# A change to a kernel

A Trainium2 kernel in raw Bass. Each change is traced through the code before it is run; then its result is given, and at the end why.

## The inputs

The reference program's inputs, by name, type and shape:

~~~text
L0_attn_x: float32 [4, 512, 256]
L0_attn_wq_codes: float32 [256, 2048]
L0_attn_wq_scales: float32 [8, 2048]
L0_attn_bq: float32 [2048]
L0_attn_wk_codes: float32 [256, 2048]
L0_attn_wk_scales: float32 [8, 2048]
L0_attn_bk: float32 [2048]
L0_attn_wv_codes: float32 [256, 2048]
L0_attn_wv_scales: float32 [8, 2048]
L0_attn_bv: float32 [2048]
L0_attn_wo_codes: float32 [2048, 256]
L0_attn_wo_scales: float32 [64, 256]
L0_attn_bo: float32 [256]
L0_ffn_W: float32 [256, 256]
L0_ffn_gate_w: float32 [8, 256]
L0_ffn_A: float32 [8, 16, 256]
L0_ffn_B: float32 [8, 256, 16]
L0_c: float32 [4, 256]
L0_wmod: float32 [256, 1536]
~~~

## The kernel

This version passes the check below. Parts that the changes do not touch are left out, as marked.

~~~python
import concourse.bass as bass
from concourse import mybir
from contextlib import ExitStack
def kernel_body(
    nc: bass.Bass,
    x: bass.AP,
    wq_codes: bass.AP,
    wq_scales: bass.AP,
    bq: bass.AP,
    wk_codes: bass.AP,
    wk_scales: bass.AP,
    bk: bass.AP,
# ... lines 13 to 25 left out
):
# ... lines 27 to 31 left out
    B, S, D = x.shape
    FEAT = wq_codes.shape[1]
    HD = 128
    P = 128
    PAIRS = FEAT // (2 * HD)
    PW = 2 * HD
    DC = D // P
    QT = S // P
    BLK = D // wq_scales.shape[0]
    NB = P // BLK
    SPB = 2
    SPP = SPB * B
    EXP, RANK = lora_a.shape[0], lora_a.shape[1]
    ER = EXP * RANK
    O = ffn_w.shape[0]
# ... lines 47 to 50 left out
    NT = B * QT
    SCORE_SCALE = float(HD) ** -0.5
    assert D == 256 and S == 512 and ER == P and B == 4
    with ExitStack() as ctx:
        def sb(name, shape, dt=f32):
            return ctx.enter_context(nc.sbuf_tensor(name, shape, dt))
        def sem(name):
            return ctx.enter_context(nc.semaphore(name))
        ident = sb("ident", [P, P])
        x_nat = sb("x_nat", [P, NT, D])
        hT_hi = sb("hT_hi", [P, DC, B * S], f32r)
        hT_lo = sb("hT_lo", [P, DC, B * S], f32r)
        hT32 = sb("hT32", [P, 2, S])
        z = sb("z", [P, 2, QT, D])
        y_acc = sb("y_acc", [P, NT, D])
        wmod_1 = y_acc[:, 0:(GA - SA) * P * DC // D].rearrange("p t d -> p (t d)").rearrange("p (c n) -> p c n", c=DC)
        w_hi = {m: sb(f"w{m}_hi", [P, 2, PW], f32r) for m in "qkvo"}
        w_lo = {m: sb(f"w{m}_lo", [P, 2, PW], f32r) for m in "qkvo"}
# ... lines 69 to 71 left out
        codes, scales = staged(0), staged(1)
        w32 = scales
        q_hi, q_lo = sb("q_hi", [P, S], f32r), sb("q_lo", [P, S], f32r)
        k_hi, k_lo = sb("k_hi", [P, S], f32r), sb("k_lo", [P, S], f32r)
        v_hi = sb("v_hi", [P, 2, QT, PW], f32r)
        v_lo = sb("v_lo", [P, 2, QT, PW], f32r)
        v32 = sb("v32", [P, 2, 2, PW])
        prob = sb("prob", [P, QT, S])
        G = P // 32
        pB = sb("pB", [P, 2, G, QT, QT, 32])
# ... lines 82 to 87 stand in the diff
        inv_sum = sb("inv_sum", [P, 4, QT])
        bv_wo = sb("bv_wo", [P, 2, D])
# ... lines 90 to 92 left out
        NH = FEAT // P
        VECS = 3 * NH + DC
        c_raw = sb("c_raw", [B * DC, P])
        vec_raw = sb("vec_raw", [VECS, P])
        vecT = sb("vecT", [P, VECS])
        bias = vecT[:, 0:3 * NH].rearrange("p (n h) -> p n h", n=3)
# ... lines 99 to 105 left out
        mv = sb("mv", [P, B, QT, 2])
        rstd = sb("rstd", [P, B, QT])
        var_eps = sb("var_eps", [P, B, QT])
        shift = var_eps
# ... lines 110 to 126 left out
        b_gb = [stage[:, 4 + b // 2, (b % 2) * O:(b % 2 + 1) * O] for b in range(B)]
# ... lines 128 to 133 stand in the diff
        iota8 = sb("iota8", [P, GT, EXP])
# ... lines 135 to 142 left out
        score_ps = [bank(f"score{i}") for i in range(QT)]
# ... lines 144 to 149 stand in the diff
            sem(n) for n in ("ld_c", "c_tr", "ld_vec", "vec_tr", "vec_ok", "ld_wmod", "ld_wmod2", "ld_ffn"))
        ld_x_first, ld_b = sem("ld_x_first"), sem("ld_b")
        ld_x = [sem(f"ld_x{b}") for b in range(B)]
        ld_w = {m: sem(f"ld_w{m}") for m in "qkvo"}
        c_exped, silu_step, mod_mm, mod_ok = (sem(n) for n in ("c_exped", "silu_step", "mod_mm", "mod_ok"))
        mod2_mm, guard_step, guard_ok, gbb_mm, gbb_ok = (
# ... lines 156 to 162 stand in the diff
        bias_ok = sem("bias_ok")
        ffn_tr, ffn_ev = sem("ffn_tr"), sem("ffn_ev")
        ln_step, ln_var, ln_rstd, z_ok = (sem(n) for n in ("ln_step", "ln_var", "ln_rstd", "z_ok"))
        h_tr, h_ev, h_hi, h_lo = (sem(n) for n in ("h_tr", "h_ev", "h_hi", "h_lo"))
        w_prod = {m: sem(f"w{m}_prod") for m in "qkvo"}
        wq_scaled = sem("wq_scaled")
        w_hi_ok = {m: sem(f"w{m}_hi_ok") for m in "qkvo"}
        w_ok = {m: sem(f"w{m}_ok") for m in "qkvo"}
        q_mm, q_hi_ok, q_ok = sem("q_mm"), sem("q_hi_ok"), sem("q_ok")
        k_mm, k_hi_ok, k_ok = sem("k_mm"), sem("k_hi_ok"), sem("k_ok")
        v_mm, v_ok, v_hi_ok, v_lo_ok = sem("v_mm"), sem("v_ok"), sem("v_hi_ok"), sem("v_lo_ok")
        s_mm, max_ok, exp_ok, inv_ok = (sem(n) for n in ("s_mm", "max_ok", "exp_ok", "inv_ok"))
        pB_ok, p_hi_ok, p_lo_ok = sem("pB_ok"), sem("p_hi_ok"), sem("p_lo_ok")
        p_land = [sem("p_land_even"), sem("p_land_odd")]
        o_mm, o_hi_ok, o_ok = sem("o_mm"), sem("o_hi_ok"), sem("o_ok")
        y_zero, y_mm, y_ok = sem("y_zero"), sem("y_mm"), sem("y_ok")
        yg_ok = [sem(f"yg_ok{b}") for b in range(B)]
        x1_ok, z2_tr, z2_ev = (sem(n) for n in ("x1_ok", "z2_tr", "z2_ev"))
        ag_mm, router_step, margin_ok, e2_ok, f_mm = (sem(n) for n in ("ag_mm", "router_step", "margin_ok", "e2_ok", "f_mm"))
        ag_ev, wmat_ok, wg_ok = sem("ag_ev"), sem("wmat_ok"), [sem(f"wg_ok{b}") for b in range(B)]
        hw_ok, hw_tr, hwT_ok, res_ok, stored = (sem(n) for n in ("hw_ok", "hw_tr", "hwT_ok", "res_ok", "stored"))
        mod_cols = wmod.rearrange("(c p) n -> p c n", p=P)
        CODES = dict(q=wq_codes, k=wk_codes, v=wv_codes, o=wo_codes)
        SCALES = dict(q=wq_scales, k=wk_scales, v=wv_scales, o=wo_scales)
        LDW = 16 * 3
        INPUT_AT = {1: 2, 3: 3}
        INPUT_BANKS = {0: score_ps[2:4], 1: o_ps, 2: o_ps, 3: (o_ps[0], ky_ps)}
# ... lines 190 to 198 left out
        def landed(p, s):
            return MOVED * (SPP // 2) * p + MOVED * (s // 2 + 1)
        def flat(v):
            return v.rearrange("p i k q -> p (i k q)")
        def turned(par, kt):
            return pT32[:, par, :, :, kt, :].rearrange("p a i q -> p i a q")
# ... lines 205 to 219 left out
        def split(t, kt):
            return t[:, kt].rearrange("p (i a q) -> p i a q", i=QT, a=G)
        block = ctx.enter_context(nc.Block())
        @block.sync
        def _(sp):
# ... lines 225 to 227 left out
            sp.dma_start(x_nat[:, 2:QT], first[:, 2:QT]).then_inc(ld_x[0], 16)
            sp.dma_start(wmod_1, mod_cols[:, :, 0:GA * P]).then_inc(ld_wmod, 16)
# ... lines 230 to 247 stand in the diff
            pair(0, first=True)
            with sp.Fori(1, PAIRS - 1) as p:
# ... lines 250 to 257 left out
        def _(pool):
# ... lines 259 to 268 left out
            def inverse_std(i):
# ... lines 270 to 275 left out
                if i >= B and i < 2 * B - 1:
                    pool.wait_ge(ln_rstd, i + 1)
                    pool.wait_ge(neg_ok, i - B + 1)
                    pool.tensor_tensor(shift[:, i % B], rstd[:, i % B], mv[:, i % B, :, 0], ALU.mult).then_inc(shift_ok, 1)
# ... lines 280 to 286 stand in the diff
                    cut, done = (slice(None), slice(None), slice(None)), p
                elif m == "o":
                    cut, done = (slice(None), j, slice(None)), 2 * p + j
                else:
                    cut, done = (slice(None), slice(None), slice(j * HD, (j + 1) * HD)), 2 * p + j
                pool.wait_ge(w_prod[m], p + 1)
# ... lines 293 to 308 stand in the diff
            def input_lo(b):
                for c in range(DC):
                    pool.wait_ge(h_hi, DC * b + c + 1)
                    pool.tensor_tensor(hT_lo[:, c, tokens(b)], hT32[:, c], hT_hi[:, c, tokens(b)].bitcast(f32),
                                       ALU.subtract).then_inc(h_lo, 1)
# ... lines 314 to 318 left out
            def prob_low(n, par, kts=range(QT)):
                for kt in kts:
# ... lines 321 to 326 stand in the diff
                pool.wait_ge(ga_ok, 2)
                pool.tensor_tensor(y_acc[:, b * QT:(b + 1) * QT], y_acc[:, b * QT:(b + 1) * QT],
                                   ga_row[:, b:b + 1].to_broadcast([P, QT, D]), ALU.mult).then_inc(yg_ok[b], 1)
# ... lines 330 to 338 left out
            def times_gb(b):
                pool.wait_ge(ffn_ev, 2)
                pool.wait_ge(gbb_ok, b // 2 + 1)
                pool.tensor_tensor(w_gb[b], wT[:, :, :], gb_row[:, b:b + 1].to_broadcast([P, DC, O]), ALU.mult).then_inc(wg_ok[b], 1)
                pool.tensor_tensor(b_gb[b], bT[:, :], gb_row[:, b], ALU.mult).then_inc(wg_ok[b], 1)
# ... lines 344 to 351 stand in the diff
                        normalise(3)
                    if first and s - 1 in INPUT_AT:
                        input_lo(INPUT_AT[s - 1])
# ... lines 355 to 360 stand in the diff
                        if not first:
                            pool.wait_ge(y_mm, DC * (n - 2))
                        parts("o", p, s - 1)
                    elif not last:
# ... lines 365 to 369 left out
                        elif s > 5:
# ... lines 371 to 375 left out
                            parts("q", p + 1, s - 6)
# ... lines 377 to 394 stand in the diff
                        pool.wait_ge(mod2_mm, 1)
# ... lines 396 to 402 stand in the diff
            pair(0, first=True)
            with pool.Fori(1, PAIRS - 1) as p:
# ... lines 405 to 407 left out
            def weighted_rows(b):
                g = (0, 0, 0, 1)[b]
                pool.wait_ge(wmat_ok, g + 1)
                rows = lora[b].rearrange("p t (e r) -> p (t e) r", e=EXP)
# ... lines 412 to 433 stand in the diff
                           bias=1.0).then_inc(mod_ok, 1)
            act.wait_ge(mod_ok, 2)
            def input_high(b, c, bank):
                act.wait_ge(h_tr, DC * b + c + 1)
                if b:
                    act.wait_ge(h_lo, DC * (b - 1) + c + 1)
                act.activation(hT32[:, c], bank[:, :], ACT.Identity, bias=modT[:, SA + c, b:b + 1],
                               scale=modT[:, CA + c, b:b + 1]).then_inc(h_ev, 1)
# ... lines 442 to 452 left out
            def v_out(count, par, half, bank=qv_ps):
                act.wait_ge(v_mm, count)
                ps = bank[:, :].rearrange("p (t f) -> p t f", t=2)
                act.activation(v_hi[:, par, 2 * half:2 * half + 2, :], ps, ACT.Copy).then_inc(v_hi_ok, 1)
# ... lines 457 to 479 stand in the diff
                act.activation(h2T[b][:, c], bank[:, :], ACT.Identity, bias=modT[:, SB + c, b:b + 1],
                               scale=modT[:, CB + c, b:b + 1]).then_inc(z2_ev, 1)
            def lora_out(b):
                if b == 0:
                    act.wait_ge(v_lo_ok, SPP * PAIRS)
                for u in range(2):
                    act.wait_ge(ag_mm, 2 * b + u + 1)
                    t = b * QT + 2 * u
                    act.activation(lora[b][:, 2 * u:2 * u + 2], ag_view(u)[:, :, 0:ER], ACT.Copy).then_inc(ag_ev, 1)
                    act.activation(logit[:, t:t + 2], ag_view(u)[:, :, ER:ER + EXP], ACT.Copy).then_inc(ag_ev, 1)
            q_high(1, 0)
            k_high(1, 0)
            def pair(p, first=False, last=False):
                for s in range(SPP):
# ... lines 494 to 521 left out
                    if last and s == 4:
# ... lines 523 to 525 left out
                        act.activation(agT[:, :, :], ky_ps[:, 0:DC * (ER + EXP)].rearrange("p (c o) -> p c o", c=DC),
# ... lines 527 to 532 stand in the diff
                    for i in range(QT):
# ... lines 534 to 540 left out
                    if first and s - 1 in INPUT_AT:
# ... lines 542 to 566 stand in the diff
                        act.wait_ge(bias_ok, p + 2)
# ... lines 568 to 595 left out
            def weighted_lora_out(b):
                act.wait_ge(hw_tr, b + 1)
                act.activation(hwT[b], hwT_bank(b)[:, :], ACT.Copy).then_inc(hwT_ok, 1)
# ... lines 599 to 612 stand in the diff
            odds(0)
# ... lines 614 to 619 left out
        def _(dve):
# ... lines 621 to 641 left out
            def statistics(b):
                for t in range(QT):
                    row_statistics(b, t)
                variances(b)
            def normalise(i):
# ... lines 647 to 654 stand in the diff
            def input_lo(b, c):
                dve.wait_ge(h_hi, DC * b + c + 1)
                dve.tensor_tensor(hT_lo[:, c, tokens(b)], hT32[:, c], hT_hi[:, c, tokens(b)].bitcast(f32),
                                  ALU.subtract).then_inc(h_lo, 1)
# ... lines 659 to 669 left out
            for t in range(QT):
                if t % 2 == 0:
# ... lines 672 to 691 stand in the diff
            def q_low(count, head):
# ... lines 693 to 695 left out
            def k_low(count, head):
# ... lines 697 to 705 stand in the diff
                if not first:
                    dve.wait_ge(bv_ok, 2 * p)
                for j in range(2):
                    bv_j = bias[:, 2, bass.ds(2 * p + j, 1)]
                    if first:
                        dve.tensor_scalar(bv_wo[:, j], w32["o"][:, j], bv_j, None, ALU.mult).then_inc(bv_ok, 1)
# ... lines 712 to 732 stand in the diff
                    h = 2 * p + s
# ... lines 734 to 738 left out
            def gate(b):
                dve.wait_ge(ga_ok, 2)
                dve.wait_ge(y_ok, QT * (SPP * (PAIRS - 1) + SPB * (b + 1)))
                dve.tensor_tensor(y_acc[:, b * QT:(b + 1) * QT], y_acc[:, b * QT:(b + 1) * QT],
                                  ga_row[:, b:b + 1].to_broadcast([P, QT, D]), ALU.mult).then_inc(yg_ok[b], 1)
# ... lines 744 to 758 stand in the diff
                    n = SPP * p + s
# ... lines 760 to 765 left out
                    def inverse():
                        dve.wait_ge(exp_ok, QT * (n + 1))
                        dve.reciprocal(inv_sum[:, s % 4], row_sum[:, s % 2]).then_inc(inv_ok, 1)
                    def turn(i):
                        dve.wait_ge(exp_ok, QT * n + i + 1)
                        if i == 0 and not early:
                            dve.wait_ge(p_land[s % 2], landed(p, s - 2))
                        if i == QT - 1 and not early:
                            dve.wait_ge(p_lo_ok, QT * (n - 1))
                        dve.transpose(pB[:, s % 2, :, i].rearrange("p g k q -> p k g q"),
                                      prob[:, i].rearrange("p (k g q) -> p k g q", k=QT, g=G)).then_inc(pB_ok, 1)
                    made = INPUT_AT[s - 1] if first and s - 1 in INPUT_AT else None
                    maximum(0)
# ... lines 779 to 794 stand in the diff
                    if not end:
                        q_low(n + 2, head_slice(p, s + 1))
                    if s == 1:
# ... lines 798 to 810 stand in the diff
                        y_add(n - 2, batch_of(s - 2), (s - 2) % 4, first and s % 2 == 0)
# ... lines 812 to 855 left out
            def residual(b):
                for i in range(2 * b, 2 * b + 2):
                    dve.wait_ge(f_mm, i + 1)
                    dve.tensor_tensor(x_nat[:, 2 * i:2 * i + 2], f_banks[i][:, :].rearrange("p (t d) -> p t d", t=2),
# ... lines 860 to 873 stand in the diff
            dve.wait_ge(z2_tr, DC * 2)
# ... lines 875 to 881 left out
        def _(pe):
            def three(dst, a, b_, first, last):
                (a_hi, a_lo), (b_hi, b_lo) = a, b_
                pe.matmul(dst, a_hi, b_hi, start=first, stop=False)
                pe.matmul(dst, a_hi, b_lo, start=False, stop=False)
                return pe.matmul(dst, a_lo, b_hi, start=False, stop=last)
# ... lines 888 to 897 stand in the diff
            for j in range(SA, GA):
# ... lines 899 to 902 left out
            def transpose_input(b):
                pe.wait_ge(z_ok, QT * (b + 1))
                banks = INPUT_BANKS[b]
                for c in range(DC):
                    for t in range(QT):
# ... lines 908 to 915 stand in the diff
                return ins
            def project_v(b, half, bank=qv_ps):
                for t in range(2):
                    first = b * S + (2 * half + t) * P
                    for c in range(DC):
                        cut = (slice(None), c, slice(first, first + P))
# ... lines 922 to 945 stand in the diff
# ... lines 946 to 983 left out
            def ffn_input(b):
# ... lines 985 to 988 left out
                if b:
                    pe.wait_ge(ag_ev, QT * b)
# ... lines 991 to 997 stand in the diff
                for t in range(QT):
                    for c in range(DC):
                        ins = pe.matmul(ag_view(t // 2)[:, t % 2], h2T[b][:, c, t * P:(t + 1) * P], agT[:, c],
                                        start=(c == 0), stop=(c == DC - 1))
                    if t % 2:
                        ins.then_inc(ag_mm, 1)
            def f_tile(b, k):
                return f_banks[2 * b + k // 2][:, (k % 2) * D:(k % 2 + 1) * D]
            def dense(b, half):
                pe.wait_ge(wg_ok[b], 2)
                for k in range(2 * half, 2 * half + 2):
                    for c in range(DC):
                        ins = pe.matmul(f_tile(b, k), h2T[b][:, c, k * P:(k + 1) * P], w_gb[b][:, c],
                                        start=(c == 0 and k % 2 == 0), stop=False)
                ins.then_inc(dense_mm, 1)
            def lora_transpose(b):
                pe.wait_ge(hw_ok, b + 1)
                if b:
                    pe.wait_ge(hwT_ok, b)
                for t in range(QT):
                    ins = pe.transpose(hwT_bank(b)[:, t * P:(t + 1) * P], lora[b][:, t], ident[:, :])
                ins.then_inc(hw_tr, 1)
            def lora_add(b):
                pe.wait_ge(hwT_ok, b + 1)
                for k in range(QT):
                    ins = pe.matmul(f_tile(b, k), hwT[b][:, k * P:(k + 1) * P], b_gb[b], start=False, stop=(k % 2 == 1))
                    if k % 2:
                        ins.then_inc(f_mm, 1)
            def pair(p, first=False, last=False):
                for s in range(SPP):
# ... lines 1028 to 1044 left out
                    if not early:
# ... lines 1046 to 1049 left out
                            pe.wait_ge(gbb_ok, s - 1)
# ... lines 1051 to 1065 stand in the diff
                        if s == SPP - 1 or s == 0:
# ... lines 1067 to 1069 left out
                        project(qv_ps, "q", nxt % 2, batch_of(nxt)).then_inc(q_mm, 1)
# ... lines 1071 to 1077 stand in the diff
                        if first and s == 4:
# ... lines 1079 to 1088 left out
                    if not early:
# ... lines 1090 to 1094 left out
                        for t in range(QT):
# ... lines 1096 to 1101 stand in the diff
                        pe.wait_ge(q_ok, n + 2)
# ... lines 1103 to 1132 left out
            with pe.Fori(1, PAIRS - 1) as p:
# ... lines 1134 to 1174 stand in the diff
_OUTS = [((4, 512, 256), "float32")]
# ... lines 1176 to 1193 left out
~~~

## The check

Each version is built for the chip and then run in the instruction-level simulator with its race detector on. The run must end, and the outputs must be finite and agree with the reference within bounds. A version can fail by a data race, a semaphore race, a deadlock, NaN or inf, wrong values, a read of memory that it has not written, or a refusal by the build. The simulator fills memory that was never written with NaN and refuses most reads of bytes that still belong to an earlier tile. The race detector takes semaphore waits and drains, with what follows from them, as order. Queue order serves between TensorE's matmuls and transposes, except in the row-tile case below; on another engine it does not order a compute instruction's write after an earlier compute instruction's read, whatever the distance. It also counts as data races, when nothing orders them, two engines on one PSUM bank and 32-partition quadrant, reads included; two matmuls from different row tiles of one tiling mode into one bank and quadrant; and two Pool instructions in which different Q7 cores both read or both write the same 16 partitions, the cores being counted from each operand's start partition. A wait on an engine's compute instruction covers its earlier compute instructions. Most reads of SBUF or PSUM bytes last written under another tensor's name are refused, padding included.

## Change 1, to the kernel above

~~~diff
--- before.py
+++ after.py
@@ -82,6 +82,8 @@
         pT32 = sb("pT32", [P, 2, G, QT, QT, 32])
         pT_hi = sb("pT_hi", [P, QT, S], f32r)
         pT_lo = sb("pT_lo", [P, QT, S], f32r)
+        end_hi = hT_hi[:, :, :].rearrange("p c (k q) -> p c k q", k=QT)
+        end_lo = hT_lo[:, :, :].rearrange("p c (k q) -> p c k q", k=QT)
         o_hi, o_lo = sb("o_hi", [P, S], f32r), sb("o_lo", [P, S], f32r)
         neg_max = sb("neg_max", [P, QT])
         row_sum = sb("row_sum", [P, 2, QT])
@@ -128,6 +130,7 @@
         h2T_a = pB[:, 0].rearrange("p g i k q -> p (g i k q)").rearrange("p (b c s) -> p b c s", b=2, c=DC)
         h2T_b = prob[:, :, :].rearrange("p (b c) s -> p b c s", c=DC)
         h2T_0 = z[:, 0].rearrange("p t d -> p (t d)").rearrange("p (c s) -> p c s", c=DC)
+        z_2 = h2T_a[:, 0].rearrange("p c (t d) -> p (c t) d", d=D)
         h2T = [h2T_0, h2T_a[:, 1], h2T_b[:, 0], h2T_b[:, 1]]
         GROUPS = ((0, 1, 2), (3,))
         GT = 3 * QT
@@ -144,6 +147,8 @@
         qv_ps, ky_ps = bank("qv"), bank("ky")
         o_ps = [bank("o"), bank("y")]
         y_ps = [o_ps[1], score_ps[3]]
+        y_end = [score_ps[2], o_ps[0]]
+        end_ps = [*score_ps[0:3], qv_ps]
         f_banks = [*score_ps[0:2], *y_ps, score_ps[2], score_ps[0], o_ps[0], ky_ps]
         ident_0, ident_ok, iota_ok, half_ok = (sem(n) for n in ("ident_0", "ident_ok", "iota_ok", "half_ok"))
         ld_c, c_tr, ld_vec, vec_tr, vec_ok, ld_wmod, ld_wmod2, ld_ffn = (
@@ -156,7 +161,8 @@
             sem(n) for n in ("mod2_mm", "guard_step", "guard_ok", "gbb_mm", "gbb_ok"))
         ga_mm, ga_ok, bo_mm, bo_ok, bv_ok, ga_bo_ok = (
             sem(n) for n in ("ga_mm", "ga_ok", "bo_mm", "bo_ok", "bv_ok", "ga_bo_ok"))
-        zb_ok, shift_ok, p_lo_dve = sem("zb_ok"), sem("shift_ok"), sem("p_lo_dve")
+        zb_ok, shift_ok = sem("zb_ok"), sem("shift_ok")
+        end_tr, end_hi_ok, p_lo_dve = sem("end_tr"), sem("end_hi_ok"), sem("p_lo_dve")
         dense_mm, neg_ok = sem("dense_mm"), sem("neg_ok")
         xb_ok = [sem(f"xb_ok{b}") for b in range(B)]
         silu_ok = sem("silu_ok")
@@ -230,18 +236,19 @@
             def load_x(b):
                 sp.dma_start(x_nat[:, b * QT:(b + 1) * QT], x[b].rearrange("(t p) d -> p t d", p=P)).then_inc(ld_x[b], 16)
             load_weights(sp, "q", 0)
+            load_weights(sp, "k", 0)
+            load_x(1)
             load_weights(sp, "v", 0)
-            load_x(1)
+            load_x(2)
             load_weights(sp, "o", 0)
-            load_x(2)
             load_x(3)
             sp.dma_start(wmod_2, mod_cols[:, :, GA * P:MODS * P]).then_inc(ld_wmod2, 16)
             def pair(p, first=False, last=False):
-                for s in range(SPP):
+                for s in range(SPP - 1 if last else SPP):
                     n = SPP * p + s
                     par = s % 2
                     sp.wait_ge(pB_ok, QT * (n + 1))
-                    for a in range(G - 1 if last and s == SPP - 1 else G):
+                    for a in range(G):
                         for g in range(G):
                             sp.dma_start(flat(pT32[32 * g:32 * (g + 1), par, a]),
                                          flat(pB[32 * a:32 * (a + 1), par, g])).then_inc(p_land[par], 16)
@@ -280,7 +287,7 @@
             def product(m, p):
                 pool.wait_ge(ld_w[m], LDW * (p + 1))
                 if m == "q":
-                    pool.wait_ge(wq_scaled, p + 1)
+                    pool.wait_ge(wq_scaled, p)
                 pool.tensor_tensor(w32[m][:, :, :], codes[m][:, :, :], scales[m][:, :, :], ALU.mult).then_inc(w_prod[m], 1)
             def parts(m, p, j):
                 if m == "v":
@@ -293,16 +300,10 @@
                 pool.tensor_tensor(w_hi[m][cut], w32[m][cut], one[:, 0:1].to_broadcast([P, PW]) if m == "o" else ones[:, 0:1].to_broadcast([P, 2, HD if m in "qk" else PW]), ALU.mult).then_inc(w_hi_ok[m], 1)
                 pool.wait_ge(w_hi_ok[m], done + 1)
                 pool.tensor_tensor(w_lo[m][cut], w32[m][cut], w_hi[m][cut].bitcast(f32), ALU.subtract).then_inc(w_ok[m], 1)
-            inverse_std(0)
-            product("q", 0)
-            parts("q", 0, 0)
-            parts("q", 0, 1)
-            inverse_std(1)
-            product("v", 0)
-            parts("v", 0, 0)
             def normalise(b):
                 pool.wait_ge(ln_rstd, b + 1)
-                pool.wait_ge(h_tr, DC * (b - 1))
+                if b > 1:
+                    pool.wait_ge(h_tr, DC * (b - 1))
                 for t in range(QT):
                     pool.tensor_scalar(z[:, b % 2, t], x_nat[:, b * QT + t], mv[:, b, t, 0:1], rstd[:, b, t:t + 1],
                                        ALU.subtract, ALU.mult).then_inc(z_ok, 1)
@@ -321,6 +322,16 @@
                     pool.wait_ge(p_hi_ok, QT * n + kt + 1)
                     pool.tensor_tensor(split(pT_lo, kt), turned(par, kt), split(pT_hi, kt).bitcast(f32),
                                        ALU.subtract).then_inc(p_lo_ok, 1)
+            inverse_std(0)
+            parts("q", 0, 0)
+            product("k", 0)
+            parts("k", 0, 0)
+            parts("q", 0, 1)
+            product("v", 0)
+            parts("v", 0, 0)
+            inverse_std(1)
+            normalise(1)
+            parts("k", 0, 1)
             v_low(1, 0, 0)
             def gate(b):
                 pool.wait_ge(y_ok, QT * (SPP * (PAIRS - 1) + SPB * (b + 1)))
@@ -344,8 +355,6 @@
             def pair(p, first=False, last=False):
                 for s in range(SPP):
                     n = SPP * p + s
-                    if first and s == 0:
-                        input_lo(1)
                     if not (first and s == 0):
                         v_low(n + 1, batch_of(s) % 2, s % 2)
                     if first and s == 2:
@@ -355,6 +364,7 @@
                     if s == 0:
                         product("o", p)
                         if first:
+                            input_lo(1)
                             inverse_std(2)
                             normalise(2)
                     elif s < 3:
@@ -377,18 +387,19 @@
                             parts("k", p + 1, s - 6)
                     elif s == 3:
                         add_gated_bo(1)
+                        add_gated_bo(2)
                     elif s == 4:
                         gate(0)
+                        times_gb(0)
                     elif s == 5:
-                        add_gated_bo(2)
                         add_gated_bo(3)
+                        times_gb(1)
                     elif s == 6:
                         inverse_std(B)
                         gate(1)
-                        times_gb(0)
                     else:
-                        for b in range(1, B):
-                            times_gb(b)
+                        times_gb(2)
+                        times_gb(3)
                     if last and s == 2:
                         add_gated_bo(0)
                     if first and s == 3:
@@ -396,7 +407,7 @@
                         for u in range(2):
                             t = (B - 1) * QT + 2 * u
                             pool.memset(y_acc[:, t:t + 2], 0.0).then_inc(y_zero, 1)
-                    if not (first and s == 0):
+                    if not (first and s == 0 or last and s == SPP - 1):
                         prob_low(n - 1, (s - 1) % 2)
                     if first and s == 1:
                         inverse_std(3)
@@ -412,22 +423,25 @@
                 weights = wmat[:, b * QT:(b + 1) * QT].rearrange("p t e -> p (t e)")
                 pool.tensor_tensor(rows, rows, weights.unsqueeze(2).to_broadcast([P, QT * EXP, RANK]), ALU.mult).then_inc(hw_ok, 1)
             inverse_std(B + 1)
-            prob_low(N - 1, 1, range(2, QT))
+            gate(2)
+            pool.wait_ge(yg_ok[2], 1)
+            pool.wait_ge(xb_ok[2], 1)
+            rows = slice(2 * QT, 3 * QT)
+            pool.tensor_tensor(x_nat[:, rows], y_acc[:, rows], x_nat[:, rows], ALU.add).then_inc(x1_ok, 1)
             inverse_std(B + 2)
             inverse_std(B + 3)
             for b in range(B):
                 weighted_rows(b)
         @block.scalar
         def _(act):
+            for i, vec in enumerate((bq, bk, bv, bo)):
+                act.dma_start(vec_raw[i * NH:min((i + 1) * NH, VECS), :], vec.rearrange("(h p) -> h p", p=P)).then_inc(ld_vec, 16)
             act.wait_ge(c_tr, 1)
             act.activation(c_exp[:, :], o_ps[0][:, 0:B * DC], ACT.Exp, scale=-1.0).then_inc(c_exped, 1)
-            for i, vec in enumerate((bq, bk, bv, bo)):
-                act.dma_start(vec_raw[i * NH:min((i + 1) * NH, VECS), :], vec.rearrange("(h p) -> h p", p=P)).then_inc(ld_vec, 16)
-            load_weights(act, "k", 0)
             def scale_codes(p):
                 act.wait_ge(ld_w["q"], LDW * (p + 1))
+                act.wait_ge(w_prod["q"], p)
                 act.activation(codes["q"][:, :, :], codes["q"][:, :, :], ACT.Copy, scale=SCORE_SCALE).then_inc(wq_scaled, 1)
-            scale_codes(0)
             act.wait_ge(mod_mm, 1)
             act.activation(modT[:, SA:SA + DC], ky_ps[:, 0:DC * B].rearrange("p (j b) -> p j b", b=B), ACT.Copy).then_inc(mod_ok, 1)
             act.activation(modT[:, CA:CA + DC], ky_ps[:, DC * B:2 * DC * B].rearrange("p (j b) -> p j b", b=B), ACT.Copy,
@@ -457,23 +471,21 @@
                 if not (isinstance(count, int) and count <= 2):
                     act.wait_ge(v_lo_ok, count - 2)
                 act.activation(v32[:, half], ps, ACT.Copy).then_inc(v_ok, 1)
-            def o_high(count):
+            def o_high(count, bank=o_ps[0]):
                 act.wait_ge(o_mm, count)
-                act.activation(o_hi[:, :], o_ps[0][:, :], ACT.Copy).then_inc(o_hi_ok, 1)
-            def prob_high(par, have):
+                act.activation(o_hi[:, :], bank[:, :], ACT.Copy).then_inc(o_hi_ok, 1)
+            def prob_high(par, have, to=pT_hi):
                 act.wait_ge(p_land[par], have)
                 for kt in range(QT):
-                    act.activation(split(pT_hi, kt), turned(par, kt), ACT.Copy).then_inc(p_hi_ok, 1)
+                    act.activation(split(to, kt), turned(par, kt), ACT.Copy).then_inc(p_hi_ok, 1)
             def rows_out(rows, i, bank, done):
                 act.activation(rows[:, 2 * i:2 * i + 2], bank[:, :].rearrange("p (b d) -> p b d", b=2), ACT.Copy).then_inc(done, 1)
             def mod_columns(first, count):
                 return ky_ps[:, first * B:(first + count) * B].rearrange("p (j b) -> p j b", b=B)
             def ffn_normalise(b):
                 act.wait_ge(shift_ok, b + 1)
-                if b == 2:
-                    act.wait_ge(dense_mm, 2)
                 for t in range(QT):
-                    act.activation(z[:, b % 2, t], x_nat[:, b * QT + t], ACT.Identity, bias=shift[:, b, t:t + 1],
+                    act.activation(z_2[:, t] if b == 2 else z[:, b % 2, t], x_nat[:, b * QT + t], ACT.Identity, bias=shift[:, b, t:t + 1],
                                    scale=rstd[:, b, t:t + 1]).then_inc(zb_ok, 1)
             def ffn_input_out(b, c, bank):
                 act.wait_ge(z2_tr, DC * b + (c + 1 if b else DC))
@@ -527,6 +539,7 @@
                                        ACT.Copy).then_inc(ffn_ev, 1)
                     if end:
                         ffn_input_out(0, 0, o_ps[0])
+                        ffn_input_out(0, 1, ky_ps)
                     if s == SPP - 1 and not last:
                         act.wait_ge(w_prod["v"], p + 2)
                         act.activation(w_hi["v"][:, :, :], w32["v"][:, :, :], ACT.Copy).then_inc(w_hi_ok["v"], 1)
@@ -542,25 +555,20 @@
                         input_high(INPUT_AT[s - 1], 1, INPUT_BANKS[INPUT_AT[s - 1]][1])
                     if last and s == SPP - 2:
                         ffn_normalise(0)
-                    if not early:
+                    if end:
+                        lora_out(0)
+                    elif not early:
                         o_high(n - 1)
                     if not end:
                         q_high(n + 2, (s + 1) % 2)
-                        if start:
-                            input_high(1, 0, INPUT_BANKS[1][0])
                         k_high(n + 2, (s + 1) % 2)
                         if start:
-                            input_high(1, 1, INPUT_BANKS[1][1])
+                            for c in range(DC):
+                                input_high(1, c, INPUT_BANKS[1][c])
+                    if not start:
+                        prob_high((s - 1) % 2, landed(p, s - 1), end_hi[:, 0] if end else pT_hi)
                     if end:
-                        ffn_input_out(0, 1, ky_ps)
-                    if not start:
-                        prob_high((s - 1) % 2, landed(p, s - 1))
-                    if end:
-                        lora_out(0)
-                        act.wait_ge(pB_ok, QT * (n + 1))
-                        for g in range(G):
-                            act.dma_start(flat(pT32[32 * g:32 * (g + 1), s % 2, G - 1]),
-                                          flat(pB[32 * (G - 1):P, s % 2, g])).then_inc(p_land[s % 2], 16)
+                        o_high(n - 1)
                     if s == SPP - 2 and not last:
                         act.wait_ge(k_hi_ok, n + 2)
                         act.activation(bias_now[:, :], bias[:, 0:2, bass.ds(2 * p + 2, 2)], ACT.Copy).then_inc(bias_ok, 1)
@@ -599,14 +607,16 @@
             def ffn_input_high(b):
                 for c in range(DC):
                     ffn_input_out(b, c, (qv_ps, ky_ps)[c])
-            o_high(N - 1)
-            prob_high(1, landed(PAIRS - 1, SPP - 1))
+            for kt in range(QT):
+                act.wait_ge(end_tr, kt + 1)
+                act.activation(end_hi[:, 1, kt], end_ps[kt][:, :], ACT.Copy).then_inc(end_hi_ok, 1)
             ffn_normalise(1)
+            o_high(N - 1, ky_ps)
+            act.wait_ge(y_mm, DC * (N - 1))
             o_high(N)
             ffn_input_high(1)
+            ffn_normalise(2)
             lora_out(1)
-            act.wait_ge(pB_ok, QT * N)
-            ffn_normalise(2)
             ffn_input_high(2)
             lora_out(2)
             ffn_input_high(3)
@@ -647,8 +657,9 @@
                 b = i % B
                 dve.wait_ge(ln_rstd, i + 1)
                 for t in range(QT):
-                    dve.tensor_scalar(z[:, b % 2, t], x_nat[:, b * QT + t], mv[:, b, t, 0:1], rstd[:, b, t:t + 1],
-                                      ALU.subtract, ALU.mult).then_inc(z_ok, 1)
+                    dve.scalar_tensor_tensor(out=z[:, b % 2, t], in0=x_nat[:, b * QT + t], scalar=mv[:, b, t, 0:1],
+                                             in1=rstd[:, b, t:t + 1].to_broadcast([P, D]), op0=ALU.subtract,
+                                             op1=ALU.mult).then_inc(z_ok, 1)
             def input_hi(b, c):
                 dve.wait_ge(h_ev, DC * b + c + 1)
                 dve.tensor_copy(hT_hi[:, c, tokens(b)], hT32[:, c]).then_inc(h_hi, 1)
@@ -672,20 +683,16 @@
                     dve.wait_ge((ld_x_first, ld_x[0])[t // 2], 16)
                 row_statistics(0, t)
             variances(0)
+            normalise(0)
+            dve.wait_ge(ld_w["q"], LDW)
+            dve.scalar_tensor_tensor(out=w32["q"][:, :, :], in0=codes["q"][:, :, :], scalar=SCORE_SCALE, in1=scales["q"][:, :, :],
+                                     op0=ALU.mult, op1=ALU.mult).then_inc(w_prod["q"], 1)
+            for c in range(DC):
+                input_hi(0, c)
+                input_lo(0, c)
             dve.wait_ge(vec_tr, 1)
             dve.tensor_copy(vecT[:, NH:VECS], o_ps[1][:, NH:VECS]).then_inc(vec_ok, 1)
             dve.tensor_scalar(vecT[:, 0:NH], o_ps[1][:, 0:NH], SCORE_SCALE, None, ALU.mult).then_inc(vec_ok, 1)
-            normalise(0)
-            for c in range(DC):
-                input_hi(0, c)
-                input_lo(0, c)
-            dve.wait_ge(ld_w["k"], LDW)
-            wk = (codes["k"], scales["k"], w32["k"])
-            dve.tensor_tensor(wk[2], wk[0], wk[1], ALU.mult).then_inc(w_prod["k"], 1)
-            dve.wait_ge(w_prod["k"], 1)
-            dve.tensor_copy(w_hi["k"][:, :, :], wk[2]).then_inc(w_hi_ok["k"], 2)
-            dve.wait_ge(w_hi_ok["k"], 2)
-            dve.tensor_tensor(w_lo["k"][:, :, :], wk[2], w_hi["k"][:, :, :].bitcast(f32), ALU.subtract).then_inc(w_ok["k"], 2)
             dve.wait_ge(vec_ok, 2)
             dve.wait_ge(ld_x[1], 16)
             statistics(1)
@@ -697,9 +704,9 @@
                 dve.wait_ge(k_hi_ok, count)
                 dve.scalar_tensor_tensor(out=k_lo[:, :], in0=ky_ps[:, :], scalar=bias[:, 1, head], in1=k_hi[:, :].bitcast(f32),
                                          op0=ALU.add, op1=ALU.subtract).then_inc(k_ok, 1)
-            def o_low(count):
+            def o_low(count, bank=o_ps[0]):
                 dve.wait_ge(o_hi_ok, count)
-                dve.tensor_tensor(o_lo[:, :], o_ps[0][:, :], o_hi[:, :].bitcast(f32), ALU.subtract).then_inc(o_ok, 1)
+                dve.tensor_tensor(o_lo[:, :], bank[:, :], o_hi[:, :].bitcast(f32), ALU.subtract).then_inc(o_ok, 1)
             def bv_through_wo(p):
                 dve.wait_ge(w_prod["o"], p + 1)
                 first = isinstance(p, int) and p == 0
@@ -712,21 +719,20 @@
                     else:
                         dve.scalar_tensor_tensor(out=bv_wo[:, j], in0=w32["o"][:, j], scalar=bv_j, in1=bv_wo[:, j],
                                                  op0=ALU.mult, op1=ALU.add).then_inc(bv_ok, 1)
-            def y_view(t):
-                return y_ps[t // 2][:, (t % 2) * D:(t % 2 + 1) * D]
-            def y_add(n, b, ring, fresh):
+            def y_view(t, banks):
+                return banks[t // 2][:, (t % 2) * D:(t % 2 + 1) * D]
+            def y_add(n, b, ring, fresh, banks=y_ps):
                 dve.wait_ge(inv_ok, n + 1)
                 for t in range(QT):
                     if t % 2 == 0:
                         dve.wait_ge(y_mm, DC * n + t // 2 + 1)
                     rows = y_acc[:, b * QT + t]
                     if fresh:
-                        dve.tensor_scalar(rows, y_view(t), inv_sum[:, ring, t:t + 1], None, ALU.mult).then_inc(y_ok, 1)
+                        dve.tensor_scalar(rows, y_view(t, banks), inv_sum[:, ring, t:t + 1], None, ALU.mult).then_inc(y_ok, 1)
                     else:
-                        dve.scalar_tensor_tensor(out=rows, in0=y_view(t), scalar=inv_sum[:, ring, t:t + 1], in1=rows,
+                        dve.scalar_tensor_tensor(out=rows, in0=y_view(t, banks), scalar=inv_sum[:, ring, t:t + 1], in1=rows,
                                                  op0=ALU.mult, op1=ALU.add).then_inc(y_ok, 1)
             q_low(1, slice(0, 1))
-            normalise(1)
             k_low(1, slice(0, 1))
             def head_slice(p, s):
                 if s < 0:
@@ -744,15 +750,13 @@
             def attended(b):
                 dve.wait_ge(yg_ok[b], 1)
                 dve.wait_ge(xb_ok[b], 1)
-                for u in range(2):
-                    t = b * QT + 2 * u
-                    dve.scalar_tensor_tensor(out=x_nat[:, t:t + 2], in0=y_acc[:, t:t + 2], scalar=1.0, in1=x_nat[:, t:t + 2],
-                                             op0=ALU.mult, op1=ALU.add).then_inc(x1_ok, 1)
-                dve.wait_ge(x1_ok, 2 * (b + 1))
+                rows = slice(b * QT, (b + 1) * QT)
+                dve.tensor_tensor(x_nat[:, rows], y_acc[:, rows], x_nat[:, rows], ALU.add).then_inc(x1_ok, 1)
+                dve.wait_ge(x1_ok, b + 1)
             def prob_low(n, par, kts):
                 for kt in kts:
                     dve.wait_ge(p_hi_ok, QT * n + kt + 1)
-                    dve.tensor_tensor(split(pT_lo, kt), turned(par, kt), split(pT_hi, kt).bitcast(f32),
+                    dve.tensor_tensor(split(end_lo[:, 0], kt), turned(par, kt), split(end_hi[:, 0], kt).bitcast(f32),
                                       ALU.subtract).then_inc(p_lo_dve, 1)
             def pair(p, first=False, last=False):
                 for s in range(SPP):
@@ -779,16 +783,20 @@
                     maximum(1)
                     maximum(2)
                     maximum(3)
-                    turn(0)
-                    turn(1)
-                    turn(2)
-                    turn(3)
-                    inverse()
-                    if start:
-                        input_hi(1, 0)
-                        input_hi(1, 1)
-                    if not early:
+                    if end:
+                        inverse()
+                        statistics(1)
+                        prob_low(n - 1, (s - 1) % 2, range(2))
                         o_low(n - 1)
+                        prob_low(n - 1, (s - 1) % 2, range(2, QT))
+                    else:
+                        turn(0)
+                        turn(1)
+                        turn(2)
+                        turn(3)
+                        inverse()
+                        if not early:
+                            o_low(n - 1)
                     if made:
                         input_hi(made, 0)
                         input_hi(made, 1)
@@ -798,13 +806,16 @@
                         bv_through_wo(p)
                     if not end:
                         k_low(n + 2, head_slice(p, s + 1))
+                    if start:
+                        input_hi(1, 0)
+                        input_hi(1, 1)
                     if early:
                         dve.wait_ge(ld_x[s + 2], 16)
                         statistics(s + 2)
                     if last and s in (4, 6):
                         attended((s - 4) // 2)
-                    if last and s in (5, 7):
-                        statistics((s - 5) // 2)
+                    if last and s == 5:
+                        statistics(0)
                     if first and s == 5:
                         dve.wait_ge(mod2_mm, 1)
                     if not early:
@@ -860,14 +871,19 @@
                                       x_nat[:, 2 * i:2 * i + 2], ALU.add).then_inc(res_ok, 1)
             dve.wait_ge(iota_ok, EXP)
             dve.wait_ge(v_lo_ok, N)
-            gate(2)
-            attended(2)
-            o_low(N - 1)
-            prob_low(N - 1, 1, range(2))
-            statistics(2)
+            def end_low(kt):
+                dve.wait_ge(end_hi_ok, kt + 1)
+                dve.tensor_tensor(end_lo[:, 1, kt], end_ps[kt][:, :], end_hi[:, 1, kt].bitcast(f32), ALU.subtract).then_inc(p_lo_dve, 1)
+            end_low(0)
+            end_low(1)
+            o_low(N - 1, ky_ps)
+            end_low(2)
+            end_low(3)
             y_add(N - 2, B - 1, 2, False)
             o_low(N)
-            y_add(N - 1, B - 1, 3, False)
+            dve.wait_ge(x1_ok, 3)
+            statistics(2)
+            y_add(N - 1, B - 1, 3, False, y_end)
             gate(B - 1)
             attended(B - 1)
             statistics(B - 1)
@@ -888,10 +904,6 @@
             pe.wait_ge(ident_ok, 1)
             pe.wait_ge(ld_c, 16)
             pe.transpose(o_ps[0][:, 0:B * DC], c_raw[:, :], ident[0:B * DC, 0:B * DC]).then_inc(c_tr, 1)
-            for i in range(20):
-                pe.transpose(score_ps[0][:, 0:P], ident[:, :], ident[:, :])
-            pe.wait_ge(ld_vec, 16 * 4)
-            pe.transpose(o_ps[1][:, 0:VECS], vec_raw[:, :], ident[0:VECS, 0:VECS]).then_inc(vec_tr, 1)
             pe.wait_ge(ld_wmod, 16)
             pe.wait_ge(silu_ok, 1)
             silu = c_silu[:, :].rearrange("p (b c) -> p c b", c=DC)
@@ -908,8 +920,12 @@
                         ins = pe.transpose(banks[c][:, t * P:(t + 1) * P], z[:, b % 2, t, c * P:(c + 1) * P], ident[:, :])
                     ins.then_inc(h_tr, 1)
             transpose_input(0)
-            def project(dst, m, j, b):
+            pe.wait_ge(ld_vec, 16 * 4)
+            pe.transpose(o_ps[1][:, 0:VECS], vec_raw[:, :], ident[0:VECS, 0:VECS]).then_inc(vec_tr, 1)
+            def project(dst, m, j, b, by_half=False):
                 for c in range(DC):
+                    if by_half:
+                        pe.wait_ge(h_lo, c + 1)
                     cut = (slice(None), c, slice(j * HD, (j + 1) * HD))
                     ins = three(dst[:, :], (w_hi[m][cut], w_lo[m][cut]),
                                 (hT_hi[:, c, tokens(b)], hT_lo[:, c, tokens(b)]), c == 0, c == DC - 1)
@@ -922,24 +938,33 @@
                         ins = three(bank[:, t * PW:(t + 1) * PW], (hT_hi[cut], hT_lo[cut]),
                                     (w_hi["v"][:, c], w_lo["v"][:, c]), c == 0, c == DC - 1)
                 return ins
-            pe.wait_ge(h_lo, DC)
             pe.wait_ge(w_ok["q"], 1)
-            project(qv_ps, "q", 0, 0).then_inc(q_mm, 1)
+            project(qv_ps, "q", 0, 0, True).then_inc(q_mm, 1)
             pe.wait_ge(w_ok["k"], 1)
             pe.wait_ge(mod_ok, 2)
             project(ky_ps, "k", 0, 0).then_inc(k_mm, 1)
-            def weighted(n, vpar, j, shared=False):
+            def weighted(n, vpar, j):
                 for kt in range(QT):
-                    if shared:
-                        pe.wait_ge((p_lo_dve, p_lo_ok)[kt // 2], (0, QT * n)[kt // 2] + kt % 2 + 1)
-                    else:
-                        pe.wait_ge(p_lo_ok, QT * n + kt + 1)
+                    pe.wait_ge(p_lo_ok, QT * n + kt + 1)
                     cut = (slice(None), vpar, kt, slice(j * HD, (j + 1) * HD))
                     ins = three(o_ps[0][:, :], (v_hi[cut], v_lo[cut]), (pT_hi[:, kt], pT_lo[:, kt]), kt == 0, kt == QT - 1)
                 ins.then_inc(o_mm, 1)
-            def out_project(t, j):
+            def weighted_end(j, bank):
+                for kt in range(QT):
+                    pe.wait_ge(p_lo_dve, QT * j + kt + 1)
+                    cut = (slice(None), (B - 1) % 2, kt, slice(j * HD, (j + 1) * HD))
+                    ins = three(bank[:, :], (v_hi[cut], v_lo[cut]), (end_hi[:, j, kt], end_lo[:, j, kt]), kt == 0, kt == QT - 1)
+                ins.then_inc(o_mm, 1)
+            def end_transposes():
+                pe.wait_ge(exp_ok, QT * SPP * PAIRS)
+                pe.wait_ge(ag_ev, QT)
+                for kt in range(QT):
+                    for i in range(QT):
+                        ins = pe.transpose(end_ps[kt][:, i * P:(i + 1) * P], prob[:, i, kt * P:(kt + 1) * P], ident[:, :])
+                    ins.then_inc(end_tr, 1)
+            def out_project(t, j, banks=y_ps):
                 cut = (slice(None), slice(t * P, (t + 1) * P))
-                ins = three(y_ps[t // 2][:, (t % 2) * D:(t % 2 + 1) * D], (o_hi[cut], o_lo[cut]),
+                ins = three(banks[t // 2][:, (t % 2) * D:(t % 2 + 1) * D], (o_hi[cut], o_lo[cut]),
                             (w_hi["o"][:, j], w_lo["o"][:, j]), True, True)
                 if t % 2:
                     ins.then_inc(y_mm, 1)
@@ -991,7 +1016,8 @@
                 for c in range(DC):
                     bank = ((o_ps[0], ky_ps) if b == 0 else (qv_ps, ky_ps))[c]
                     for t in range(QT):
-                        ins = pe.transpose(bank[:, t * P:(t + 1) * P], z[:, b % 2, t, c * P:(c + 1) * P], ident[:, :])
+                        rows = z_2[:, t] if b == 2 else z[:, b % 2, t]
+                        ins = pe.transpose(bank[:, t * P:(t + 1) * P], rows[:, c * P:(c + 1) * P], ident[:, :])
                     ins.then_inc(z2_tr, 1)
             def lora_rows(b):
                 pe.wait_ge(z2_ev, DC * (b + 1))
@@ -1051,15 +1077,15 @@
                         if last and s == 4:
                             pe.wait_ge(ffn_ev, 2)
                         if end:
-                            pe.wait_ge(z2_ev, 1)
+                            pe.wait_ge(v_ok, n + 1)
+                            lora_rows(0)
                         if first and s - 1 in INPUT_AT:
                             pe.wait_ge(h_ev, DC * INPUT_AT[s - 1] + 1)
                         if not (first and s < 3):
                             pe.wait_ge(o_ok, n - 2)
                         weighted(n - 2, batch_of(s - 2) % 2, s % 2)
                     if end:
-                        pe.wait_ge(v_ok, n + 1)
-                        lora_rows(0)
+                        end_transposes()
                     if not end:
                         if first:
                             pe.wait_ge(h_lo, DC * (batch_of(nxt) + 1 if nxt else B))
@@ -1071,7 +1097,6 @@
                         if s == SPP - 1 or s == 0:
                             pe.wait_ge(w_ok["k"], 2 * p + (3 if s else 2))
                         if start:
-                            transpose_input(1)
                             pe.wait_ge(v_ok, 1)
                         if first and s == 2:
                             pe.wait_ge(mod_ok, 5)
@@ -1096,6 +1121,8 @@
                             if t == 2:
                                 pe.wait_ge(exp_ok, QT * (n + 1))
                             out_project(t, s % 2)
+                    if start:
+                        transpose_input(1)
                     if not end:
                         if s == SPP - 1:
                             pe.wait_ge(w_ok["v"], p + 2)
@@ -1134,41 +1161,42 @@
                 pair(p)
             pair(PAIRS - 1, last=True)
             N = SPP * PAIRS
+            weighted_end(0, ky_ps)
             pe.wait_ge(o_ok, N - 2)
-            weighted(N - 2, (B - 1) % 2, 0)
-            dense(0, 0)
+            weighted_end(1, o_ps[0])
             pe.wait_ge(o_ok, N - 1)
             pe.wait_ge(y_ok, QT * (N - 2))
             for t in range(QT):
                 out_project(t, 0)
-            weighted(N - 1, (B - 1) % 2, 1, shared=True)
+            ffn_input(1)
+            dense(0, 0)
+            pe.wait_ge(o_ok, N)
+            for t in range(QT):
+                out_project(t, 1, y_end)
             dense(0, 1)
-            ffn_input(1)
-            pe.wait_ge(o_ok, N)
+            lora_rows(1)
             pe.wait_ge(y_ok, QT * (N - 1))
-            for t in range(QT):
-                out_project(t, 1)
-            lora_rows(1)
+            dense(1, 0)
             ffn_input(2)
+            dense(1, 1)
             lora_rows(2)
+            ffn_input(3)
+            pe.wait_ge(y_ok, QT * N)
             dense(2, 0)
-            pe.wait_ge(y_ok, QT * N)
-            dense(1, 0)
-            dense(1, 1)
-            ffn_input(3)
             lora_rows(3)
+            dense(3, 0)
             pe.wait_ge(ag_ev, QT * B)
-            dense(3, 0)
+            lora_transpose(0)
             dense(3, 1)
-            lora_transpose(0)
+            lora_transpose(1)
             lora_add(0)
-            lora_transpose(1)
+            lora_transpose(2)
             lora_add(1)
-            pe.wait_ge(res_ok, 2)
+            pe.wait_ge(res_ok, 1)
             dense(2, 1)
-            for b in (2, 3):
-                lora_transpose(b)
-                lora_add(b)
+            lora_transpose(3)
+            lora_add(2)
+            lora_add(3)
 _INS = ["L0_attn_x", "L0_attn_wq_codes", "L0_attn_wq_scales", "L0_attn_bq", "L0_attn_wk_codes", "L0_attn_wk_scales",
         "L0_attn_bk", "L0_attn_wv_codes", "L0_attn_wv_scales", "L0_attn_bv", "L0_attn_wo_codes", "L0_attn_wo_scales",
         "L0_attn_bo", "L0_ffn_W", "L0_ffn_gate_w", "L0_ffn_A", "L0_ffn_B", "L0_c", "L0_wmod"]
~~~

### Trace

1. The diff, in order:
- `end_hi`, `end_lo` view `hT_hi`, `hT_lo`. `z_2` views the first half of `pB[:, 0]`. `y_end` is score2 and o0; `end_ps` is score0 to score2 and qv.
- SP loads k itself and skips the last step's 16 pB DMAs.
- Pool: `wq_scaled` threshold one lower, first q product removed, k product and parts added, `normalise(1)` added, `times_gb` and `add_gated_bo` moved, last `prob_low` gone, `gate(2)` and the x1 add of batch 2 added.
- ScalarE: vec DMAs first, `scale_codes(0)` gone, new tail.
- VectorE: `normalise` as `scalar_tensor_tensor`, q product, vec copies later, `x1_ok` counts by one, `end_low`.
- TensorE: warm-up gone, vec transpose later, `by_half`, `weighted_end`, `end_transposes`, new tail order.

2. First weights. VectorE waits `ld_w["q"]` 48 and increments `w_prod["q"]` to 1. Pool `parts("q", 0, 0)` waits 1. VectorE needs `ln_rstd` 1 for `normalise(0)`, and Pool's `inverse_std(0)` stands in front of the parts, so there is no cycle. The next pair: `scale_codes(1)` waits `w_prod["q"]` 1 and raises `wq_scaled` to 1; Pool's `product("q", 1)` waits 1. The counts agree, and the new wait orders ScalarE's in-place write after VectorE's read.

3. k parts: `w_ok["k"]` goes 1, 2, now from Pool. TensorE waits 1 before the first projection and 2 at s=0. The second part stands behind `normalise(1)`, which needs only `statistics(1)` on VectorE, after `vec_tr`. TensorE issues that transpose before any k wait. Closed.

4. Can `z_ok` 4 be met by Pool's increments? Pool's `normalise(1)` waits `ln_rstd` 2, which follows `statistics(1)`, issued behind VectorE's `normalise(0)`; a wait on VectorE covers its earlier instructions. So the first four are VectorE's. z[:, 1] is fresh there; for b=2 the wait is `h_tr` 2 as before.

5. `by_half` waits `h_lo` 1, then 2. VectorE does hi then lo per c, so each half is ready. ScalarE's `input_high(1, c)` waits `h_lo` c+1.

6. The vec copies now stand after `input_lo(0, 1)`. Is ScalarE's `q_high(1, 0)` still ordered after them? Formerly `normalise(0)` and the transposes carried that order. Now `q_mm` does not cover the copies. Whether `q_high` waits `vec_ok` is in left-out lines. VectorE's own `q_low` follows `dve.wait_ge(vec_ok, 2)`. This remains a risk, not a finding.

7. `transpose_input(1)` writes o1, which held the vec transpose. At s=0 TensorE's scores need q, whose `q_low` comes after the vec reads on VectorE. In the new place it precedes the v projection; ScalarE's `input_high(1, c)` comes after `k_high(2)`, and VectorE's `input_hi(1, c)` after `k_low(2)`. Pool does `product("o", 0)` first, then `input_lo(1)`. All go forward.

8. Step s=7, n=N-1. TensorE waits `v_ok` N, then `lora_rows(0)` needs `z2_ev` 2, given by two `ffn_input_out(0, ...)` early in ScalarE's step. `lora_out(0)` yields `ag_ev` 4. `weighted(N-3)` needs `p_lo_ok` QT*(N-2), exactly Pool's last after its s=6. `end_transposes` waits `exp_ok` QT*N and `ag_ev` 4, then writes score0 to score2 and qv. VectorE's maxima precede the exps. No bank has a pending reader.

9. `prob_high` writes `end_hi[:, 0]`, over hT_hi. Its last readers are v projections; `lora_out(0)` first waits `v_lo_ok` N, which follows `v_mm` N. VectorE's `end_lo` writes follow through `p_hi_ok`. The shape is [P, 2, 4, 512], so `split` gets 512 columns. Same tensor name, so no foreign bytes.

10. Does anything wait for the missing turn or DMA of step N-1? The two printed `pB_ok` QT*N waits (the s=7 one and the tail one) are removed, and SP stops after s=6, with `landed(p, 6)` met. Transpose layout: `end_ps[kt]` column i*128+q is prob[:, i, kt block] turned, equal to `(i a q)`.

11. Tail. `weighted_end(0)` writes ky after `p_lo_dve` 1 to 4; `weighted_end(1)` writes o0 after `o_ok` N-2 and counts 5 to 8. `o_high(N)` overwrites `o_hi` after `y_mm` DC*(N-1), so the projections have read it; `o_low(N)` follows `o_hi_ok` N. `y_end`: score2 was released by `p_lo_dve` 8, o0 by `o_ok` N. `y_add(N-1)` reads `y_end`.

12. f banks: score0 and score1 are free after count 8. o1 and score3 are free after `y_ok` QT*(N-1), score2 and o0 after QT*N, each waited before its `dense`. `dense(3, 1)` in ky follows `ag_ev` 16 and `z2_ev` 8. `dense(2, 1)` reuses score0 and waits `res_ok` 1, the residual of f bank 0.

13. Was the old `res_ok` 2 also guarding `hwT_bank(2)` or `(3)`? That function is left out. If it were score1, a race would follow; all eight banks but qv carry f tiles, so qv is the natural home. Open but unlikely.

14. z_2: ScalarE writes pB[:, 0] for batch 2 after having waited `p_land[0]` for step N-2, so the DMA reads are done. h2T[1] is the other half. z[:, 0] stays h2T_0, so the dropped `dense_mm` wait is not needed. Batch 3 writes z[:, 1] after `z2_tr` 4.

15. `x1_ok`: VectorE gives 1 and 2, Pool 3, VectorE 4. Pool's `gate(2)` waits `y_ok` QT*(N-2), issued by VectorE after `attended(1)` waited 2. VectorE waits 3 before `statistics(2)`. No ambiguous increment.

16. Deadlock in the tail: `ffn_normalise(1)` needs `statistics(1)`, done in s=7. `ffn_normalise(2)` needs `o_low(N)`, whose `o_high(N)` ScalarE issued earlier. `ffn_input(2)` needs `ag_ev` 8, and ScalarE's `lora_out(1)` needs only `lora_rows(1)`. No cycle. `times_gb(0)` at s=4 waits `ffn_ev` 2, which ScalarE gives within s=4; its destination's aliases are partly left out.

17. Operands: the new VectorE ops take at most one PSUM input, and Pool touches only SBUF. Legal.

18. Weighing: no printed line gives a fault. The riskiest new access is `end_hi[:, 0]` over hT_hi, closed by `act.wait_ge(v_lo_ok, SPP * PAIRS)`. The residue is the hidden `vec_ok` wait and `hwT_bank`, either of which would give a data race. The forecast is a pass.

Verdict before the run: it passes the check (chance of passing: 75 in 100).

### Result

The version passed the check. It also gave the right result on a Trainium2 chip.

## Why change 1 passed

A near version failed with a data race:

~~~text
RaceCondition: Single-core race (core 0)
WRITE(pT_hi) without proper synchronization with prior op READ(pT_hi) which is PE instruction #3875, but this WRITE is only synchronized with PE instructions through #3872.
Prior Instruction I-5492 :  PE Matmult out=[dt.float32@o_set:[[512, 128], [1, 512]]] in=[dt.float32r@pT_hi_set:[[2048, 128], [1, 512]], dt.float32r@v_lo_set+128:[[2048, 128], [1, 128]]] start_tensor_calc=False stop_tensor_calc=False tile_size=(128, 128) tile_position=(0, 0) 
[cut]
~~~

From that version to this one (the hunks that bear on the fault; 3 others are left out):

~~~diff
--- before.py
+++ after.py
@@ -83,6 +83,6 @@
         pT_hi = sb("pT_hi", [P, QT, S], f32r)
         pT_lo = sb("pT_lo", [P, QT, S], f32r)
-        end_hi = hT_hi[:, 0].rearrange("p (k q) -> p k q", k=QT)
-        end_lo = hT_lo[:, 0].rearrange("p (k q) -> p k q", k=QT)
+        end_hi = hT_hi[:, :, :].rearrange("p c (k q) -> p c k q", k=QT)
+        end_lo = hT_lo[:, :, :].rearrange("p c (k q) -> p c k q", k=QT)
         o_hi, o_lo = sb("o_hi", [P, S], f32r), sb("o_lo", [P, S], f32r)
         neg_max = sb("neg_max", [P, QT])
@@ -475,8 +475,8 @@
                 act.wait_ge(o_mm, count)
                 act.activation(o_hi[:, :], bank[:, :], ACT.Copy).then_inc(o_hi_ok, 1)
-            def prob_high(par, have):
+            def prob_high(par, have, to=pT_hi):
                 act.wait_ge(p_land[par], have)
                 for kt in range(QT):
-                    act.activation(split(pT_hi, kt), turned(par, kt), ACT.Copy).then_inc(p_hi_ok, 1)
+                    act.activation(split(to, kt), turned(par, kt), ACT.Copy).then_inc(p_hi_ok, 1)
             def rows_out(rows, i, bank, done):
                 act.activation(rows[:, 2 * i:2 * i + 2], bank[:, :].rearrange("p (b d) -> p b d", b=2), ACT.Copy).then_inc(done, 1)
@@ -567,5 +567,5 @@
                                 input_high(1, c, INPUT_BANKS[1][c])
                     if not start:
-                        prob_high((s - 1) % 2, landed(p, s - 1))
+                        prob_high((s - 1) % 2, landed(p, s - 1), end_hi[:, 0] if end else pT_hi)
                     if end:
                         o_high(n - 1)
@@ -757,5 +757,5 @@
                 for kt in kts:
                     dve.wait_ge(p_hi_ok, QT * n + kt + 1)
-                    dve.tensor_tensor(split(pT_lo, kt), turned(par, kt), split(pT_hi, kt).bitcast(f32),
+                    dve.tensor_tensor(split(end_lo[:, 0], kt), turned(par, kt), split(end_hi[:, 0], kt).bitcast(f32),
                                       ALU.subtract).then_inc(p_lo_dve, 1)
             def pair(p, first=False, last=False):
@@ -950,9 +950,9 @@
                     ins = three(o_ps[0][:, :], (v_hi[cut], v_lo[cut]), (pT_hi[:, kt], pT_lo[:, kt]), kt == 0, kt == QT - 1)
                 ins.then_inc(o_mm, 1)
-            def weighted_end(j, bank, parts):
+            def weighted_end(j, bank):
                 for kt in range(QT):
                     pe.wait_ge(p_lo_dve, QT * j + kt + 1)
                     cut = (slice(None), (B - 1) % 2, kt, slice(j * HD, (j + 1) * HD))
-                    ins = three(bank[:, :], (v_hi[cut], v_lo[cut]), (parts[0][:, kt], parts[1][:, kt]), kt == 0, kt == QT - 1)
+                    ins = three(bank[:, :], (v_hi[cut], v_lo[cut]), (end_hi[:, j, kt], end_lo[:, j, kt]), kt == 0, kt == QT - 1)
                 ins.then_inc(o_mm, 1)
             def end_transposes():
@@ -1162,7 +1162,7 @@
             pair(PAIRS - 1, last=True)
             N = SPP * PAIRS
-            weighted_end(0, ky_ps, (pT_hi, pT_lo))
+            weighted_end(0, ky_ps)
             pe.wait_ge(o_ok, N - 2)
-            weighted_end(1, o_ps[0], (end_hi, end_lo))
+            weighted_end(1, o_ps[0])
             pe.wait_ge(o_ok, N - 1)
             pe.wait_ge(y_ok, QT * (N - 2))
~~~

The tightest place is step N-1. There the change moves `o_high(n - 1)` behind `prob_high`. In other steps `o_high(n - 1)` comes first, and its `act.wait_ge(o_mm, count)` at N-2 would cover `weighted(N-3)`, which reads `pT_hi`. TensorE now issues `lora_rows(0)` before that `weighted`, so the `ag_mm` waits in `lora_out(0)` do not cover it either.

The near version wrote `pT_hi` in this place. Its message names a matmul reading `pT_hi` and `v_lo_set+128`: parity 0, kt 0, head 1, exactly `weighted(n - 2, batch_of(s - 2) % 2, s % 2)` at s=7. The write was ordered only through #3872, likely the last matmul of `lora_rows(0)`; the read is #3875, likely the third of `three` at kt 0.

`end_hi[:, 0] if end else pT_hi` removes the overlap. The low parts go to `end_lo[:, 0]` and `weighted_end` reads both. The new target lies over `hT_hi`, whose last readers are the v projections. `lora_out(0)` stands before `prob_high` and waits `v_lo_ok` at N and `ag_mm`, whose matmuls follow those projections on TensorE; VectorE follows through `p_hi_ok`. The rule, a write needs a wait covering the earlier read on another engine, comes from the message and the stated check.

The trace in hindsight. The forecast was right. Step 9 decided it, by clearing `end_hi[:, 0]` over `hT_hi`. It never asked why `pT_hi` was left, nor noted that `o_high(n - 1)` had moved behind `prob_high`, which is the hazard the near version shows.

Step 1 is false in "skips the last step's 16 pB DMAs": SP issued (G-1)*G = 12 there, and ScalarE issued the other 4, also removed.

Steps 6, 13 and 16 rested on left-out lines (`vec_ok`, `hwT_bank`, aliases of `times_gb`), and step 9 in part on the body of `v_low`. The pass settles for the checker that step 6's order and step 13's bank hold, without showing which line does it. The trace named no second fault.

To carry over. When a change moves a consumer step such as `o_high` behind a buffer write on the same engine, check whether its semaphore wait was what freed that buffer, and if the write is redirected, find the wait that covers the new buffer's last readers.
